# A change to a kernel

A Trainium2 kernel in raw Bass. Each change is traced through the code before it is run; then its result is given, and at the end why.

## The inputs

The reference program's inputs, by name, type and shape:

~~~text
L0_attn_x: float32 [4, 1024, 128]
L0_attn_norm_w: float32 [128]
L0_attn_in_proj_w: float32 [512, 128]
L0_attn_conv_w: float32 [256, 4]
L0_attn_conv_b: float32 [256]
L0_attn_x_proj_w: float32 [48, 256]
L0_attn_dt_proj_w: float32 [256, 16]
L0_attn_dt_proj_b: float32 [256]
L0_attn_A_log: float32 [256, 16]
L0_attn_D: float32 [256]
L0_attn_out_proj_w: float32 [128, 256]
L0_attn_norm_f_w: float32 [128]
L0_ffn_W1: float32 [8, 128, 512]
L0_ffn_b1: float32 [8, 512]
L0_ffn_W2: float32 [8, 512, 128]
L0_ffn_b2: float32 [8, 128]
L0_ffn_gate_W: float32 [128, 8]
L0_ffn_shared_W: float32 [128, 128]
L0_ffn_shared_b: float32 [128]
L0_ffn_gamma: float32 [128]
L0_ffn_beta: float32 [128]
L1_attn_Wq: float32 [16, 128, 8]
L1_attn_bq: float32 [16, 8]
L1_attn_Wk: float32 [16, 128, 8]
L1_attn_bk: float32 [16, 8]
L1_attn_Wv: float32 [16, 128, 8]
L1_attn_bv: float32 [16, 8]
L1_attn_Wo: float32 [128, 128]
L1_attn_bo: float32 [128]
L1_ffn_router_w: float32 [128, 64]
L1_ffn_w1: float32 [64, 128, 128]
L1_ffn_w2: float32 [64, 64, 128]
~~~

## The kernel

This version passes the check below. Parts that the changes do not touch are left out, as marked.

~~~python
from contextlib import ExitStack
import numpy as np
import concourse.bass as bass
from concourse import mybir
F32 = mybir.dt.float32
F32R = mybir.dt.float32r
BF16 = mybir.dt.bfloat16
I32 = mybir.dt.int32
U32 = mybir.dt.uint32
ALU = mybir.AluOpType
ACT = mybir.ActivationFunctionType
AX = mybir.AxisListType
# ... lines 13 to 16 left out
CH = 512
# ... lines 18 to 20 left out
def chunk(tile, i, n=CH):
    return tile[:, bass.ds(i * n, n)]
# ... lines 23 to 30 left out
def past(i, n=2):
    return not (isinstance(i, int) and i < n)
D_IN = 256
NST = 16
RANK = 16
TAPS = 4
RING = 4
# ... lines 38 to 43 left out
def filled(keep, done):
    return 16 * sum(s is done for _, s in zero_fills(keep))
def mamba_front(nc, io, keep):
    XN, U, DT, G, XT = keep["XN"], keep["U"], keep["DT"], keep["G"], keep["XT"]
    with ExitStack() as ctx:
        sb = lambda n, s, d=F32: ctx.enter_context(nc.sbuf_tensor("a_" + n, s, d))
        sem = lambda n: ctx.enter_context(nc.semaphore(n))
        bank = lambda n: ctx.enter_context(nc.psum_tensor(n, [P, CH], F32))
# ... lines 52 to 160 left out
        def _(act):
            nc.scalar.preload_act_table_set(LN_EXP)
            act.wait_ge(s_zero, 4)
            def square(i, k):
                if past(i):
                    act.wait_ge(s_ms, i - 1)
                nc.scalar.activation(SQ[:, k, :], chunk(XT, i), ACT.Square).then_inc(s_sq, 1)
            def inverse(i, k):
                act.wait_ge(s_ms, i + 1)
                if past(i):
# ... lines 171 to 174 left out
            def branch(b, h):
                for c in range(2):
                    act.wait_ge(s_xps, b * 4 + h * 2 + c + 1)
                    nc.scalar.activation(XB[:, c, bass.ds(b * pad + TAPS - 1 + h * CH, CH)], ps_x[c][:],
                                         ACT.Copy).then_inc(s_xb, 1)
# ... lines 180 to 194 left out
            nc.scalar.activation(dt_full[:].rearrange("p c n -> p (c n)"), ps_bc[0][:], ACT.Copy).then_inc(s_wc, 1)
# ... lines 196 to 202 left out
            def exps(i, k):
                act.wait_ge(s_bcps, i + 1)
                nc.scalar.activation(chunk(G, i), ps_bc[k][:], ACT.Copy).then_inc(s_hi, 1)
                for c in range(2):
                    act.wait_ge(s_dtps, i * 2 + c + 1)
                    if past(i):
# ... lines 209 to 213 left out
                for c in range(2):
                    act.wait_ge(s_e, i * 2 + c + 1)
                    if past(i):
# ... lines 217 to 220 left out
        def _(dve):
# ... lines 222 to 224 left out
            def normed(i, k):
                dve.wait_ge(s_r, i + 1)
                nc.vector.scalar_tensor_tensor(out=chunk(XN, i), in0=chunk(XT, i), scalar=norm_w[:, 0:1],
# ... lines 228 to 241 left out
                                                                 in1=out, op0=ALU.mult, op1=ALU.add)
                        ins.then_inc(s_cv if k == TAPS - 1 else s_tap, 1)
            dve.wait_ge(s_x[0], 16)
            normed(0, 0)
            normed(1, 1)
            dve.wait_ge(s_zero, 4 + 2 * BATCH)
            for b in range(1, BATCH):
                dve.wait_ge(s_x[b], 16)
                for h in range(2):
                    normed(b * 2 + h, h)
                    conv(b - 1, h)
            for h in range(2):
                conv(BATCH - 1, h)
            def add_ln(i, k):
                for c in range(2):
                    dve.wait_ge(s_l, i * 2 + c + 1)
                    dve.wait_ge(s_t2, i * 2 + c + 1)
                    nc.vector.tensor_tensor(chunk2(DT, c, i), chunk2(DT, c, i), L[:, k, c, :], ALU.add).then_inc(s_c, 1)
            def softplus(i, k):
                dve.wait_ge(s_hi, i + 1)
                nc.vector.scalar_tensor_tensor(out=chunk(G, i), in0=chunk(G, i).bitcast(F32), scalar=low[:, 0:1],
                                               in1=ps_bc[k][:], op0=ALU.mult, op1=ALU.add).then_inc(s_g, 1)
                for c in range(2):
                    dve.wait_ge(s_abs, i * 2 + c + 1)
                    nc.vector.tensor_scalar(chunk2(DT, c, i), ps_dt[k][c][:], dt_b[:, c:c + 1], 0.0,
                                            ALU.add, ALU.max).then_inc(s_rel, 1)
                for c in range(2):
                    dve.wait_ge(s_e, i * 2 + c + 1)
                    if past(i):
                        dve.wait_ge(s_t2, i * 2 + c - 3)
                    nc.vector.tensor_scalar(W[:, k, c, :], E[:, k, c, :], 1.0, -1.0, ALU.add, ALU.add).then_inc(s_t, 1)
                if past(i, 1):
                    add_ln(i - 1, 1 - k)
            dve.wait_ge(s_low, 4)
            twos(dve, NCH, softplus)
            add_ln(NCH - 1, 1)
        @block.tensor
        def _(pe):
            pe.wait_ge(s_zero, 3)
            def mean_square(i, k):
                pe.wait_ge(s_sq, i + 1)
                if past(i):
                    pe.wait_ge(s_lnr, i - 1)
                nc.tensor.matmul(ps_rms[k][:], ones[:], SQ[:, k, :], start=True, stop=True).then_inc(s_ms, 1)
            def x_branch(i):
                pe.wait_ge(s_xn, i + 1)
                for c in range(2):
                    if past(i, 1):
                        pe.wait_ge(s_xb, i * 2 + c - 1)
                    nc.tensor.matmul(ps_x[c][:], in_w[:, c * P:(c + 1) * P], chunk(XN, i),
                                     start=True, stop=True).then_inc(s_xps, 1)
            mean_square(0, 0)
            mean_square(1, 1)
            pe.wait_ge(s_w, 16 * 7)
            x_branch(0)
            with pe.Fori(1, NCH // 2) as j:
                for k in range(2):
                    mean_square(j * 2 + k, k)
                    x_branch(j * 2 + k - 1)
            x_branch(NCH - 1)
            for c in range(2):
                mm = nc.tensor.matmul(ps_bc[0][:, c * D_IN:(c + 1) * D_IN], xp_dt[:, c * P:(c + 1) * P], dt_w[:], start=True, stop=True)
            mm.then_inc(s_wp, 1)
            pe.wait_ge(s_wc, 1)
            pe.wait_ge(s_xp, 16 * 4)
            pe.wait_ge(s_xb, 2 * NCH)
            def x_proj(i, k):
                pe.wait_ge(s_u, i * 2 + 2)
                if past(i):
                    pe.wait_ge(s_g, i - 1)
                for c in range(2):
                    mm = nc.tensor.matmul(ps_bc[k][:], xp_bc[:, c, :], chunk2(U, c, i), start=c == 0, stop=c == 1)
                mm.then_inc(s_bcps, 1)
                for c in range(2):
                    if past(i):
                        pe.wait_ge(s_rel, i * 2 + c - 3)
                    for d in range(2):
                        mm = nc.tensor.matmul(ps_dt[k][c][:], dt_full[:, d, c * P:(c + 1) * P], chunk2(U, d, i), start=d == 0, stop=d == 1)
                    mm.then_inc(s_dtps, 1)
            twos(pe, NCH, x_proj)
# ... lines 322 to 329 stand in the diff
        sem = lambda n: ctx.enter_context(nc.semaphore(n))
        bank = lambda n: ctx.enter_context(nc.psum_tensor(n, [P, CH], F32))
        sel = sb("sel", [P, 2 * NST, P], F32R)
        ident, selw = keep["ident"], keep["selw"]
        A = sb("A", [P, 2, NST])
        Dw = sb("D", [P, 2])
        DU = sb("DU", [P, 2, 2, CH])
        dA = sb("dA", [P, 2, 2, CH])
        H = sb("H", [P, RING, 2, CH])
        B_sb = keep["X1"][:, RING * CH:(RING + 2) * CH].rearrange("p (k n) -> p k n", n=CH)
        inp = keep["X1"][:, (RING + 2) * CH:(RING + 4) * CH].rearrange("p (k n) -> p k n", n=CH)
        HC = sb("HC", [P, RING, 2, CH])
        diag = sb("diag", [P, 2, P])
        C_sb = keep["X1"][:, 0:RING * CH].rearrange("p (k n) -> p k n", n=CH)
        last = sb("last", [P, 2, NST])
        ps_in = [ctx.enter_context(nc.psum_tensor(f"ps_in{k}", [P, 2, CH], F32)) for k in range(2)]
        ps_b = [ps_in[k][:, 1, :] for k in range(2)]
        ps_c, ps_m = bank("ps_c"), bank("ps_m")
        ps_y = [bank(f"ps_y{c}") for c in range(2)]
        s_w = sem("s_weights")
        s_sel = sem("s_sel")
        s_a = sem("s_A")
        s_b = sem("s_b_spread")
        s_c = sem("s_c_spread")
        s_da = sem("s_decay")
        s_cs = sem("s_c_copied")
        s_du = sem("s_dt_u")
        s_in = sem("s_input")
        s_h = sem("s_state")
        s_hl = sem("s_state_saved")
        s_hc = sem("s_c_times_state")
        s_y = sem("s_y_added")
        s_out = sem("s_y_out")
        s_own = sem("s_own_step")
        s_zt = sem("s_zero_rows")
        zero = keep["X1"][:, T:T + ZERO]
        s_m, s_mc, s_mi = sem("s_b_spread_early"), sem("s_b_copied"), sem("s_input_by_pool")
        keep["used"] += [s_w, s_sel, s_a, s_b, s_c, s_da, s_cs, s_du, s_in, s_h, s_hl, s_hc, s_y, s_out, s_own, s_m, s_mc, s_mi, s_zt]
        ctx.enter_context(nc.allow_non_contiguous_dma(reason="small per-feature vectors"))
        block = ctx.enter_context(nc.Block())
        @block.sync
        def _(sp):
            sp.dma_start(A[:], io["A_log"].rearrange("(c p) n -> p c n", p=P)).then_inc(s_w, 16)
            sp.dma_start(Dw[:], io["D"].rearrange("(c p) -> p c", p=P)).then_inc(s_w, 16)
            for dst, src in zip(keep["back_w"], (io["in_wT"][:, D_IN:2 * D_IN], io["out_wT"].rearrange("(c p) n -> p c n", p=P),
                                                 io["norm_f_w"].rearrange("(p a) -> p a", a=1))):
                sp.dma_start(dst[:], src).then_inc(keep["s_kw"], 16)
            sp.wait_ge(s_zt, 1)
            for rows, done in zero_fills(keep):
                n, width = rows.shape
                sp.dma_start(rows.rearrange("(p a) n -> p (a n)", p=P), zero[:, 0:n // P * width]).then_inc(done, 16)
        @block.gpsimd
        def _(pool):
            nc.gpsimd.memset(zero, 0.0).then_inc(s_zt, 1)
            def times_c(i, g):
                pool.wait_ge(s_cs, i * N + g + 1)
                pool.wait_ge(s_h, i * 2 * N + 2 * g + 2)
                if past(i, 1) or g >= RING:
# ... lines 388 to 402 stand in the diff
                for h in range(2):
                    chunk_of(b, h)
        @block.scalar
        def _(act):
            nc.scalar.preload_act_table_set(LN_EXP)
            act.wait_ge(s_w, 32)
            nc.scalar.activation(A[:], A[:], ACT.Exp).then_inc(s_a, 1)
            act.wait_ge(s_a, 2)
            def save(g):
                nc.scalar.activation(last[:, :, g], H[:, g % RING, :, CH - 1], ACT.Copy).then_inc(s_hl, 1)
            def y_out(i):
                for c in (1, 0):
# ... lines 415 to 431 stand in the diff
                            save(g - 2)
                        elif h == 1 and g < 2:
                            save(N - 2 + g)
                        else:
                            act.sem_inc(s_own, 1)
                    for c in (1, 0):
                        out = (ps_in[k][:] if g in BY_POOL else dA[:, k])[:, c, :]
                        nc.scalar.activation(out, chunk2(DT, c, i), ACT.Exp,
                                             scale=A[:, c, g:g + 1]).then_inc(s_da, 1)
                    act.wait_ge(s_c, i * N + g + 1)
                    if past(i, 1) or g >= RING:
# ... lines 443 to 449 stand in the diff
            chunk_of(0, 1)
            with act.Fori(1, BATCH) as b:
                for h in range(2):
                    chunk_of(b, h)
            y_out(NCH - 1)
        @block.vector
        def _(dve):
            for q in range(4):
                nc.vector.tensor_copy(sel[:, :, q * 32:(q + 1) * 32], selw[:]).then_inc(s_sel, 1)
            dve.wait_ge(s_a, 1)
            nc.vector.tensor_scalar(A[:], A[:], -1.0, None, ALU.mult).then_inc(s_a, 1)
            dve.wait_ge(s_w, 32)
            for c in range(2):
                nc.vector.tensor_scalar(diag[:, c, :], ident[:], Dw[:, c:c + 1], None, ALU.mult).then_inc(s_sel, 1)
            def chunk_of(b, h):
                i = b * 2 + h
                both = lambda a: a[:, :, bass.ds(i * CH, CH)]
                nc.vector.tensor_tensor(DU[:, h], both(DT), both(U), ALU.mult).then_inc(s_du, 1)
                def input_of(g):
                    k = g % 2
                    dve.wait_ge(s_b, i * ND + by_dve(g) + 1)
                    if g == 0:
                        dve.wait_ge(s_du, i + 1)
                    if past(i, 1) or g >= 2:
                        dve.wait_ge(s_h, i * 2 * N + 2 * (g - 1))
                    nc.vector.tensor_tensor(ps_in[k][:], DU[:, h], row_wide(ps_b[k], 2), ALU.mult).then_inc(s_in, 1)
                def state(g, c):
                    k = g % 2
                    n = i * 2 * N + 2 * g
                    decay, new = dA[:, k], ps_in[k][:]
                    if g in BY_POOL:
# ... lines 481 to 487 stand in the diff
                            dve.wait_ge(s_hl, b * N + g - RING + 1)
                        elif h == 1 and g < RING:
                            dve.wait_ge(s_hl, b * N + N - RING + 1 + g)
                    dve.wait_ge(s_da, n + 2 - c)
                    if past(i, 1) or g >= RING:
                        dve.wait_ge(s_hc, n + 2 - c - 2 * RING)
                    nc.vector.tensor_tensor_scan(H[:, g % RING, c, :], decay[:, c, :], new[:, c, :],
                                                 last[:, c, g:g + 1] if h else 0.0, ALU.mult, ALU.add).then_inc(s_h, 1)
                input_of(0)
                for g in range(N):
                    state(g, 1)
                    if g + 1 < N and g + 1 not in BY_POOL:
                        input_of(g + 1)
                    state(g, 0)
            chunk_of(0, 0)
            chunk_of(0, 1)
            with dve.Fori(1, BATCH) as b:
                for h in range(2):
                    chunk_of(b, h)
        @block.tensor
        def _(pe):
            pe.wait_ge(s_sel, 6)
            def spread(i, g):
                k = g % 2
                if past(i, 1) or g >= 2:
                    pe.wait_ge(s_h, i * 2 * N + 2 * (g - 2) + 1)
                if g not in BY_POOL:
                    nc.tensor.matmul(ps_b[k], sel[:, g, :], chunk(G, i), start=True, stop=True).then_inc(s_b, 1)
# ... lines 516 to 525 stand in the diff
                        nc.tensor.matmul(ps_y[c][:], diag[:, c, :], chunk2(U, c, i), start=False, stop=False, skip_group_check=True)
                for c in (1, 0):
                    pe.wait_ge(s_hc, i * 2 * N + 2 * g + 2 - c)
                    if g == 0 and past(i, 1):
                        pe.wait_ge(s_out, i * 2 - c)
                    nc.tensor.matmul(ps_y[c][:], ident[:], HC[:, g % RING, c, :], start=g == 0, stop=g == N - 1,
                                     skip_group_check=True).then_inc(s_y, 1)
            def chunk_of(i, last):
                for g in range(N):
                    if g + 2 < N:
# ... lines 536 to 551 stand in the diff
                chunk_of(i, False)
            chunk_of(NCH - 1, True)
            add(NCH - 1, N - 1)
def mamba_back(nc, io, keep):
    XN, U, XT, X1 = keep["XN"], keep["U"], keep["XT"], keep["X1"]
    ones, ident, eps = keep["ones"], keep["ident"], keep["eps"]
    with ExitStack() as ctx:
        sb = lambda n, s, d=F32: ctx.enter_context(nc.sbuf_tensor("k_" + n, s, d))
        def sem(n):
            keep["used_too"].append(ctx.enter_context(nc.semaphore("k_" + n)))
            return keep["used_too"][-1]
        banks = lambda n: [ctx.enter_context(nc.psum_tensor(f"k_{n}{k}", [P, CH], F32)) for k in range(2)]
        z_w, out_w, norm_w = keep["back_w"]
        s_w = keep["s_kw"]
        centre = sb("centre", [P, P])
        SZ = sb("SZ", [P, 2, T])
        SQ = sb("SQ", [P, 2, CH])
        R = sb("R", [P, 2, CH])
        SQ2 = sb("SQ2", [P, 2, CH])
        R2 = sb("R2", [P, 2, CH])
        ps_o, ps_m, ps_c, ps_v = banks("ps_o"), banks("ps_m"), banks("ps_c"), banks("ps_v")
        ps_z = (ps_c, ps_v)
        s_z, s_sz, s_g, s_ce, s_o, s_t, s_sq, s_m = (sem(n) for n in (
            "z_psum", "silu_z", "gated", "centring", "out_psum", "out", "squares", "mean_square"))
        s_ln, s_r, s_n, s_x, s_c, s_q2, s_v, s_l2, s_r2, s_f = (sem(n) for n in (
            "ln", "inv_rms", "rms_normed", "x_added", "centred", "squares2", "variance", "ln2", "inv_std", "x1"))
        ctx.enter_context(nc.allow_non_contiguous_dma(reason="small per-feature vectors"))
        block = ctx.enter_context(nc.Block())
        def pipeline(*stages):
            for step in range(NCH + 4):
                for lag, stage in stages:
                    if 0 <= step - lag < NCH:
                        stage(step - lag, (step - lag) % 2)
        @block.gpsimd
        def _(pool):
            for used in keep["used"]:
                pool.sem_clear(used)
        @block.scalar
        def _(act):
            nc.scalar.preload_act_table(ACT.Silu)
            def silu(i, k):
                for c in range(2):
                    act.wait_ge(s_z, i * 2 + c + 1)
                    nc.scalar.activation(chunk2(SZ, c, i), ps_z[k][c][:], ACT.Silu).then_inc(s_sz, 1)
            twos(act, NCH, silu)
            nc.scalar.preload_act_table_set(LN_EXP)
            def squares(i, k):
                act.wait_ge(s_t, i + 1)
                if i >= 2:
                    act.wait_ge(s_m, i - 1)
                nc.scalar.activation(SQ[:, k, :], chunk(X1, i), ACT.Square).then_inc(s_sq, 1)
            def inv_rms(i, k):
                act.wait_ge(s_m, i + 1)
                if i >= 2:
                    act.wait_ge(s_n, i - 1)
                nc.scalar.activation(R[:, k, :], ps_m[k][:], ACT.Ln, bias=eps[:, 0:1]).then_inc(s_ln, 1)
                act.wait_ge(s_ln, i + 1)
                nc.scalar.activation(R[:, k, :], R[:, k, :], ACT.Exp, scale=-0.5).then_inc(s_r, 1)
            def squares2(i, k):
                act.wait_ge(s_c, i + 1)
                if i >= 2:
                    act.wait_ge(s_v, i - 1)
                nc.scalar.activation(SQ2[:, k, :], ps_c[k][:], ACT.Square).then_inc(s_q2, 1)
            def inv_std(i, k):
                act.wait_ge(s_v, i + 1)
                if i >= 2:
                    act.wait_ge(s_f, i - 1)
                nc.scalar.activation(R2[:, k, :], ps_v[k][:], ACT.Ln, bias=eps[:, 0:1]).then_inc(s_l2, 1)
                act.wait_ge(s_l2, i + 1)
                nc.scalar.activation(R2[:, k, :], R2[:, k, :], ACT.Exp, scale=-0.5).then_inc(s_r2, 1)
            pipeline((1, squares), (2, inv_rms), (3, squares2), (4, inv_std))
        @block.vector
        def _(dve):
            nc.vector.tensor_tensor(centre[:], ident[:], ones[:], ALU.subtract).then_inc(s_ce, 1)
            with dve.Fori(0, NCH) as i:
                for c in range(2):
                    dve.wait_ge(s_sz, i * 2 + c + 1)
                    nc.vector.tensor_tensor(chunk2(U, c, i), chunk2(U, c, i), chunk2(SZ, c, i), ALU.mult).then_inc(s_g, 1)
            dve.wait_ge(s_w, 48)
            def residual(i, k):
                dve.wait_ge(s_o, i + 1)
                nc.vector.tensor_tensor(chunk(X1, i), ps_o[k][:], chunk(XT, i), ALU.add).then_inc(s_t, 1)
            def rms_norm(i, k):
                dve.wait_ge(s_r, i + 1)
                dve.wait_ge(s_sq, i + 1)
                nc.vector.scalar_tensor_tensor(out=chunk(X1, i), in0=chunk(X1, i), scalar=norm_w[:, 0:1],
                                               in1=R[:, k, :], op0=ALU.mult, op1=ALU.mult).then_inc(s_n, 1)
                dve.wait_ge(s_n, i + 1)
                nc.vector.tensor_tensor(chunk(X1, i), chunk(X1, i), chunk(XT, i), ALU.add).then_inc(s_x, 1)
            def layer_norm(i, k):
                dve.wait_ge(s_r2, i + 1)
                nc.vector.tensor_tensor(chunk(X1, i), ps_c[k][:], R2[:, k, :], ALU.mult).then_inc(s_f, 1)
            pipeline((2, rms_norm), (0, residual), (4, layer_norm))
        @block.tensor
        def _(pe):
            pe.wait_ge(s_w, 48)
            def z_proj(i, k):
                for c in range(2):
                    if past(i):
                        pe.wait_ge(s_sz, i * 2 + c - 3)
                    nc.tensor.matmul(ps_z[k][c][:], z_w[:, c * P:(c + 1) * P], chunk(XN, i), start=True, stop=True).then_inc(s_z, 1)
# ... lines 653 to 661 left out
            def mean_square(i, k):
# ... lines 663 to 665 left out
                nc.tensor.matmul(ps_m[k][:], ones[:], SQ[:, k, :], start=True, stop=True).then_inc(s_m, 1)
            def centred(i, k):
# ... lines 668 to 670 left out
                nc.tensor.matmul(ps_c[k][:], centre[:], chunk(X1, i), start=True, stop=True).then_inc(s_c, 1)
# ... lines 672 to 677 left out
def mamba(nc, io, keep):
    with ExitStack() as ctx:
        sb = lambda n, s, d=F32: ctx.enter_context(nc.sbuf_tensor("m_" + n, s, d))
        own = dict(keep, used=[], back_w=(sb("z_w", [P, D_IN]), sb("out_w", [P, 2, P]), sb("norm_f_w", [P, 1])), XT=sb("XT", [P, T]), XN=sb("XN", [P, T]), U=sb("U", [P, 2, T]))
        with ExitStack() as inner:
            sb = lambda n, s, d=F32: inner.enter_context(nc.sbuf_tensor("m_" + n, s, d))
            own.update(DT=sb("DT", [P, 2, T]), G=sb("G", [P, T], F32R), selw=sb("selw", [P, 2 * NST, P // 4]))
# ... lines 685 to 687 left out
NT = T // P
# ... lines 689 to 699 left out
FIRSTB = [sum(n for _, _, n in QUADS[:q]) for q in range(NQ + 1)]
# ... lines 701 to 712 left out
def row_wide(ap, n):
    return ap.unsqueeze(1).broadcast_to([ap.shape[0], n, ap.shape[1]])
# ... lines 715 to 719 left out
def ffn(nc, io, keep):
# ... lines 721 to 723 left out
    with ExitStack() as ctx:
# ... lines 725 to 728 left out
        bank = lambda n: ctx.enter_context(nc.psum_tensor("f_" + n, [P, CH], F32))
# ... lines 730 to 773 left out
        XT = sb("XT", [P, 2, CH])
# ... lines 775 to 786 left out
        s_l, s_gelu, s_x1t, s_rt, s_d, s_exp, s_m, s_rk = (sem(n) for n in (
# ... lines 788 to 892 left out
        def _(act):
            nc.scalar.preload_act_table_set(LN_EXP)
            for i in range(NCH):
                act.wait_ge(s_tr, i + 1)
                nc.scalar.activation(X1t[:, i * PER:(i + 1) * PER, :].rearrange("p t n -> p (t n)"), ps_t[i % 2][:], ACT.Copy).then_inc(s_x1t, 1)
# ... lines 898 to 932 left out
            for i in range(NCH):
                act.wait_ge(s_x2, i + 1)
                nc.scalar.activation(chunk(X2, i), ps_t[i % 2][:], ACT.Copy).then_inc(s_x2c, 1)
        @block.vector
        def _(dve):
# ... lines 938 to 966 left out
            nc.vector.tensor_tensor(M[:].rearrange("p (e t) -> p t e", t=NT), oh[:, 0], oh[:, 1], ALU.add).then_inc(s_m, 1)
# ... lines 968 to 972 left out
            for g, (lo, hi) in enumerate(GROUPS):
                also(nc.vector.tensor_tensor(more[:, g], wide(seen[:, :, hi - 1], KMAX), row_wide(steps[:], E0), ALU.is_gt))
# ... lines 975 to 988 left out
            for g in range(NGR):
                also(nc.vector.tensor_tensor(ended[:, first:first + GBLK[g], :], row_wide(ends[0:1, g * E0:(g + 1) * E0], GBLK[g]),
# ... lines 991 to 1004 left out
            for i in range(NCH):
                dve.wait_ge(s_sh, i + 1)
                nc.vector.tensor_tensor(ACC[:, i * PER:(i + 1) * PER, :], ps_y[i % 2][:].rearrange("p (t n) -> p t n", n=P),
                                        row_wide(sh_b[:], PER), ALU.add).then_inc(s_shb, 1)
# ... lines 1009 to 1047 left out
            def combine(i):
# ... lines 1049 to 1052 left out
                mark(nc.vector.tensor_tensor(X1t[:, part, :], X1t[:, part, :], row_wide(beta[:], PER), ALU.add))
# ... lines 1054 to 1089 left out
            for q in range(NQ):
# ... lines 1091 to 1094 left out
                elif q == BESIDE + 1:
                    variance(0, combine(1))
                elif q == BESIDE + 2:
                    residual(0)
                elif q == BESIDE + 3:
                    normalise(0)
                elif q == NQ - 1:
                    variance(1, combine(5))
                elif q >= NQ - 4:
# ... lines 1104 to 1112 left out
        def _(pe):
# ... lines 1114 to 1124 left out
            pe.wait_ge(s_m, 1)
# ... lines 1126 to 1239 left out
def attn_project(nc, io, keep, dram):
    X2, Vt, Q, K = keep["X2"], keep["Vt"], keep["Q"], keep["K"]
    with ExitStack() as ctx:
        sb = lambda n, s, d=F32: ctx.enter_context(nc.sbuf_tensor("p_" + n, s, d))
        sem = lambda n: ctx.enter_context(nc.semaphore("p_" + n))
        bank = lambda n: ctx.enter_context(nc.psum_tensor("p_" + n, [P, CH], F32))
# ... lines 1246 to 1271 left out
        def _(pool):
            nc.gpsimd.memset(zero[:], 0.0).then_inc(s_z, 1)
            for i in range(NCH):
                if i >= 2:
                    pool.wait_ge(s_v, i - 1)
                nc.gpsimd.tensor_copy(stage[:, i % 2, :], chunk(X2, i)).then_inc(s_st, 1)
# ... lines 1278 to 1284 left out
        def _(act):
            act.wait_ge(s_w, 16 * 6)
            def split(i, k):
# ... lines 1288 to 1292 left out
                for x in range(2):
                    act.wait_ge(s_r, i * 2 + x + 1)
                    nc.scalar.activation(parts[:, i % RQ, x, 1, :], rest[:, k, x, :], ACT.Copy).then_inc(s_p1, 1)
# ... lines 1296 to 1301 left out
            for i in range(NCH):
                split(i, i % 2)
                if i in HEADS_AT:
                    heads(HEADS_AT.index(i))
        @block.vector
        def _(dve):
# ... lines 1308 to 1312 left out
            def split(i, k):
# ... lines 1314 to 1318 left out
                nc.vector.tensor_tensor(Vt[:, bass.ds(i * PER, PER), :], ps_v[k][:].rearrange("p (t n) -> p t n", n=P),
                                        row_wide(v_b, PER), ALU.add).then_inc(s_vt, 1)
# ... lines 1321 to 1324 left out
        def _(pe):
            pe.wait_ge(s_w, 16 * 6)
            def project(i, k):
                for x in range(2):
                    if past(i):
                        pe.wait_ge(s_r, i * 2 + x - 3)
                    nc.tensor.matmul(ps[k][x][:], w[x], chunk(X2, i), start=True, stop=True).then_inc(s_ps, 1)
                pe.wait_ge(s_st, i + 1)
                if past(i):
# ... lines 1334 to 1375 left out
def use_of(gi, kind, i=0):
    return BEGIN[gi] + [u[:2] for u in USES[gi]].index((kind, i))
# ... lines 1378 to 1387 left out
def pair_use(gi, n):
    return 2 * (gi * NB + n) + 2 * sum(at <= (gi, n) for at in TURNS)
# ... lines 1390 to 1393 left out
def attend_and_route(nc, io, keep, dram, slots):
    Vt, CX, ident, Q, K, s_ld = keep["Vt"], keep["CX"], keep["ident"], keep["Q"], keep["K"], keep["s_ld"]
    X, XM, ex, oh, w2 = keep["X2t"], keep["XM"], keep["over"], keep["oh"], keep["w2"]
    with ExitStack() as ctx:
        sb = lambda n, s, d=F32: ctx.enter_context(nc.sbuf_tensor("t_" + n, s, d))
        sem = lambda n: ctx.enter_context(nc.semaphore("t_" + n))
        bank = lambda n, m=1: ctx.enter_context(nc.psum_tensor("t_" + n, [P, m * CH], F32))
# ... lines 1401 to 1443 left out
        s_m, s_mb = sem("mask_f32"), sem("mask")
# ... lines 1445 to 1462 left out
        def _(sp):
# ... lines 1464 to 1476 left out
            for gi in range(TG):
# ... lines 1478 to 1484 left out
                elif g == 1:
# ... lines 1486 to 1492 left out
        def _(pool):
            nc.gpsimd.memset(VG[:].rearrange("p k t n -> p (k t n)"), 0.0).then_inc(s_m, 1)
            nc.gpsimd.memset(maskf[:], 0.0).then_inc(s_m, 1)
            pool.wait_ge(s_m, 2)
            nc.gpsimd.affine_select(out=maskf[:], in_=maskf[:], compare_op=ALU.is_ge, fill=NEG, base=0,
                                    pattern=[[-1, P]], channel_multiplier=1).then_inc(s_m, 1)
            nc.gpsimd.memset(VG[:].rearrange("p k t (j n) -> p (k t j) n", n=VW)[:, :, DK:DK + 1], 1.0).then_inc(s_m, 1)
            pool.wait_ge(s_m, 4)
# ... lines 1501 to 1510 left out
            nc.gpsimd.iota(iota_i, pattern=[[0, QTR], [1, E1]], base=0, channel_multiplier=0).then_inc(s_m, 1)
            nc.gpsimd.iota(dest_i, pattern=[[P * TOPK, NT], [1, TOPK]], base=-BEYOND, channel_multiplier=TOPK).then_inc(s_m, 1)
            nc.gpsimd.memset(trif, 1.0).then_inc(s_m, 1)
            pool.wait_ge(s_m, 7)
            nc.gpsimd.affine_select(out=trif, in_=trif, compare_op=ALU.is_gt, fill=0.0, base=0,
                                    pattern=[[1, P]], channel_multiplier=-1).then_inc(s_m, 1)
# ... lines 1517 to 1541 left out
            for gi in range(TG):
                for n, (c, kt, r) in enumerate(BLOCKS):
                    if n == 2 and gi + 1 < TG:
                        v_group(gi + 1)
                    if n == 5 and gi % NG == 1:
# ... lines 1547 to 1549 left out
                        nc.gpsimd.tensor_tensor(rows, rows, row_wide(bo[:], QTR), ALU.add).then_inc(s_bo, 1)
# ... lines 1551 to 1572 left out
        def _(act):
# ... lines 1574 to 1576 left out
            def context(gi, c):
# ... lines 1578 to 1580 left out
                nc.scalar.activation(CT[:, c, :], ps_c[:], ACT.Copy).then_inc(s_ev, 1)
            def turned(q, k):
                for p in range(2):
# ... lines 1584 to 1586 left out
                    elif q:
                        act.wait_ge(s_p1, route_use(q - 1, "logits") + 1)
                    nc.scalar.activation(CXT[:, p, :], ps_s[p][:, 0:CH], ACT.Copy).then_inc(s_exp, 1)
# ... lines 1590 to 1599 left out
            for gi in range(TG):
                q = gi // NG - 1
                for n, (c, kt, r) in enumerate(BLOCKS):
                    wd = CH - r * P
                    if q >= 0 and (gi % NG, n) in TURN:
                        turned(q, TURN.index((gi % NG, n)))
# ... lines 1606 to 1625 left out
        def _(dve):
            dve.sem_inc(s_mx, BANKS1)
            dve.sem_inc(s_mp, 1)
            dve.wait_ge(s_m, 3)
# ... lines 1630 to 1790 left out
            dve.wait_ge(s_m, 8)
# ... lines 1792 to 1802 left out
            for gi in range(TG):
# ... lines 1804 to 1809 left out
                for k, (kind, i, n, _) in enumerate(USES[gi]):
# ... lines 1811 to 1816 left out
                    elif kind == "max":
                        parts(gi + 1, use)
                    elif kind == "context":
                        divide(gi - i, i, use)
                    elif kind == "out":
# ... lines 1822 to 1824 left out
                    elif kind == "logits":
                        logits_copy(q, use, 0, QTR)
                        beside = choose(q, 0, QTR)
                    elif i == 0:
# ... lines 1829 to 1860 left out
        def _(pe):
# ... lines 1862 to 1946 left out
            for gi in range(TG):
# ... lines 1948 to 1950 left out
                for n in range(NB):
                    if q >= 0 and (g, n) in TURN:
                        for p in range(2):
                            turn_rows(q, TURN.index((g, n)), p)
                    for x in range(4):
                        if x < 2:
                            scores(gi, n, x)
                        elif x == 2 and gi * NB + n >= LAG:
                            product((gi * NB + n - LAG) // NB, (n - LAG) % NB)
                        for k, (kind, i, *when) in enumerate(USES[gi]):
# ... lines 1961 to 1965 left out
                            elif kind == "max":
                                turn_max(gi + 1, use)
                            elif kind == "context":
                                turn_context(gi - i, i, use)
                            elif kind == "out":
                                project(q, i, use)
                            elif kind == "logits":
# ... lines 1973 to 2002 left out
def moe_experts(nc, io, keep, slots, out4, last_rows):
    ident, w1, w2, over, overT = keep["ident"], keep["w1"], keep["w2"], keep["over"], keep["overT"]
    RX = 4
    with ExitStack() as ctx:
        sb = lambda n, s, d=F32: ctx.enter_context(nc.sbuf_tensor("e_" + n, s, d))
        sem = lambda n: ctx.enter_context(nc.semaphore("e_" + n))
        bank = lambda n: ctx.enter_context(nc.psum_tensor("e_" + n, [P, CH], F32))
# ... lines 2010 to 2041 left out
        def _(sp):
            def load(i, r):
                if past(i, RX):
# ... lines 2045 to 2062 left out
        def _(act):
            nc.scalar.preload_act_table(ACT.Silu)
            def x_copy(i, k):
                act.wait_ge(s_x, i + 1)
                if past(i):
                    act.wait_ge(s_u, i - 1)
                nc.scalar.activation(xT[:, k, :], ps_x[k][:], ACT.Copy).then_inc(s_xc, 1)
            def silu(i, k):
                act.wait_ge(s_u, i + 1)
                if past(i):
# ... lines 2073 to 2075 left out
            def h_copy(i, k):
                act.wait_ge(s_t, i + 1)
                if past(i):
                    act.wait_ge(s_y, i - 1)
                nc.scalar.activation(HT[:, k].rearrange("p c n -> p (c n)"), ps_t[k][:, 0:GE // 2 * P], ACT.Copy).then_inc(s_tc, 1)
            def last_row(i, k):
                act.wait_ge(s_yc, i + 1)
                if past(i):
                    act.wait_ge(s_yl[k], (i - k) * 8)
                nc.scalar.activation(YL[96:P, k, :], ps_y[k][96:P, :], ACT.Copy).then_inc(s_l, 1)
# ... lines 2086 to 2088 left out
            def step(i, k):
# ... lines 2090 to 2093 left out
                if past(i, 1):
# ... lines 2095 to 2098 left out
            for c in range(NT // 2 // PER):
                act.wait_ge(s_ot, c + 1)
                nc.scalar.activation(overT[:, c * PER:(c + 1) * PER, :].rearrange("p t n -> p (t n)"), ps_x[c % 2][:], ACT.Copy).then_inc(s_oc, 1)
# ... lines 2102 to 2138 left out
        def _(pe):
            pe.wait_ge(keep["s_ew"], 16 * (NGE + 2))
            def turn(i, k, r):
                pe.wait_ge(s_ld[r], (i - r) * (16 // RX) + 16)
                if past(i):
# ... lines 2144 to 2147 left out
            def up(i, k):
                pe.wait_ge(s_xc, i + 1)
                if past(i):
# ... lines 2151 to 2155 left out
            def turn_hidden(i, k):
                pe.wait_ge(s_h, i + 1)
                if past(i):
# ... lines 2159 to 2162 left out
            def down(i, k):
                pe.wait_ge(s_tc, i + 1)
                if past(i):
# ... lines 2166 to 2171 left out
            def step(i, k, r):
                turn(i + 1, 1 - k, (r + 1) % RX)
                up(i, k)
                if past(i, 1):
# ... lines 2176 to 2192 left out
def moe_combine(nc, io, keep, out4, last_rows, out):
    X, XM, ident, overT = keep["X2t"], keep["XM"], keep["ident"], keep["overT"]
    NP = NT // PER
    with ExitStack() as ctx:
# ... lines 2197 to 2199 left out
        last = sb("last", [P, 2, P])
# ... lines 2201 to 2205 left out
        s_ld = [sem(f"rows_loaded{c}") for c in range(NP)]
# ... lines 2207 to 2211 left out
        def _(pool):
            nc.gpsimd.memset(last[:], 0.0).then_inc(s_z, 1)
        @block.sync
        def _(sp):
            sp.wait_ge(s_z, 1)
            for h in range(2):
                sp.dma_start(last[h * E1:(h + 1) * E1, h, :], last_rows).then_inc(s_ll, 16)
            for c in range(NP):
# ... lines 2220 to 2226 left out
        def _(pe):
            pe.wait_ge(s_ll, 32)
            for c in range(NP):
# ... lines 2230 to 2235 left out
                for u in range(PER):
                    t = c * PER + u
                    mm = nc.tensor.matmul(ps[c % 4][:, u * P:(u + 1) * P], overT[:, t // 2, :], last[:, t % 2, :],
# ... lines 2239 to 2330 left out
~~~

## The check

Each version is built for the chip and then run in the instruction-level simulator with its race detector on. The run must end, and the outputs must be finite and agree with the reference within bounds. A version can fail by a data race, a semaphore race, a deadlock, NaN or inf, wrong values, a read of memory that it has not written, or a refusal by the build. The simulator fills memory that was never written with NaN and refuses most reads of bytes that still belong to an earlier tile.

## Change 1, to the kernel above

~~~diff
--- before.py
+++ after.py
@@ -322,8 +322,9 @@
 def mamba_scan(nc, io, keep):
     U, DT, G = keep["U"], keep["DT"], keep["G"]
     N = NST
-    BY_POOL = [g for g in range(N) if g % 4 == 3]
-    by_dve = lambda g: g // 4 * 3 + min(g % 4, 3)
+    BY_POOL = [2, 5, 8, 11, 14]
+    NP = len(BY_POOL)
+    by_dve = lambda g: g - sum(x < g for x in BY_POOL)
     ND = by_dve(N)
     with ExitStack() as ctx:
         sb = lambda n, s, d=F32: ctx.enter_context(nc.sbuf_tensor("s_" + n, s, d))
@@ -388,15 +389,17 @@
                     pool.wait_ge(s_y, i * 2 * N + 2 * (g - RING) + 2)
                 nc.gpsimd.tensor_tensor(HC[:, g % RING], H[:, g % RING], row_wide(C_sb[:, g % RING, :], 2), ALU.mult).then_inc(s_hc, 2)
             def input_of(i, h, g):
-                pool.wait_ge(s_mc, i * len(BY_POOL) + g // 4 + 1)
+                j = BY_POOL.index(g)
+                pool.wait_ge(s_mc, i * NP + j + 1)
                 if g == BY_POOL[0]:
                     pool.wait_ge(s_du, i + 1)
-                nc.gpsimd.tensor_tensor(inp, DU[:, h], row_wide(B_sb[:, g // 4 % 2, :], 2), ALU.mult).then_inc(s_mi, 2)
+                nc.gpsimd.tensor_tensor(inp, DU[:, h], row_wide(B_sb[:, (h * NP + j) % 2, :], 2), ALU.mult).then_inc(s_mi, 2)
             def chunk_of(b, h):
+                input_of(b * 2 + h, h, BY_POOL[0])
                 for g in range(N):
-                    if g + 3 in BY_POOL:
+                    times_c(b * 2 + h, g)
+                    if g in BY_POOL[:-1]:
                         input_of(b * 2 + h, h, g + 3)
-                    times_c(b * 2 + h, g)
             chunk_of(0, 0)
             chunk_of(0, 1)
             with pool.Fori(1, BATCH) as b:
@@ -415,17 +418,17 @@
                     act.wait_ge(s_y, i * 2 * N + 2 * N - c)
                     act.sem_inc(s_own, 1)
                     nc.scalar.activation(chunk2(U, c, i), ps_y[c][:], ACT.Copy).then_inc(s_out, 1)
-            def b_copy(i, g):
-                act.wait_ge(s_m, i * len(BY_POOL) + g // 4 + 1)
-                if past(i, 1) or g >= 8:
-                    act.wait_ge(s_mi, i * 2 * len(BY_POOL) + 2 * (g // 4 - 1))
-                nc.scalar.activation(B_sb[:, g // 4 % 2, :], ps_m[:], ACT.Copy).then_inc(s_mc, 1)
+            def b_copy(i, h, j):
+                act.wait_ge(s_m, i * NP + j + 1)
+                if past(i, 1) or j >= 2:
+                    act.wait_ge(s_mi, 2 * (i * NP + j - 1))
+                nc.scalar.activation(B_sb[:, (h * NP + j) % 2, :], ps_m[:], ACT.Copy).then_inc(s_mc, 1)
             def chunk_of(b, h):
                 i = b * 2 + h
                 for g in range(N):
                     k = g % 2
                     if g == 0:
-                        b_copy(i, BY_POOL[0])
+                        b_copy(i, h, 0)
                     if past(i, 1) or g >= 2:
                         act.wait_ge(s_h, i * 2 * N + 2 * (g - 1))
                         if h == 0 and g >= 2:
@@ -443,7 +446,7 @@
                         act.wait_ge(s_hc, i * 2 * N + 2 * (g - RING + 1))
                     nc.scalar.activation(C_sb[:, g % RING, :], ps_c[:], ACT.Copy).then_inc(s_cs, 1)
                     if g in BY_POOL[:-1]:
-                        b_copy(i, g + 4)
+                        b_copy(i, h, BY_POOL.index(g) + 1)
                     if g == 2 and past(i, 1):
                         y_out(i - 1)
             chunk_of(0, 0)
@@ -481,7 +484,7 @@
                         decay, new = ps_in[k][:], inp
                     if c == 1:
                         if g in BY_POOL:
-                            dve.wait_ge(s_mi, i * 2 * len(BY_POOL) + 2 * (g // 4) + 2)
+                            dve.wait_ge(s_mi, 2 * (i * NP + BY_POOL.index(g) + 1))
                         else:
                             dve.wait_ge(s_in, i * ND + by_dve(g) + 1)
                         if h == 0 and g >= RING:
@@ -516,10 +519,10 @@
                 if past(i, 1) or g >= 1:
                     pe.wait_ge(s_cs, i * N + g)
                 nc.tensor.matmul(ps_c[:], sel[:, N + g, :], chunk(G, i), start=True, stop=True).then_inc(s_c, 1)
-            def spread_early(i, g):
-                if past(i, 1) or g >= 4:
-                    pe.wait_ge(s_mc, i * len(BY_POOL) + g // 4)
-                nc.tensor.matmul(ps_m[:], sel[:, g, :], chunk(G, i), start=True, stop=True).then_inc(s_m, 1)
+            def spread_early(i, j):
+                if past(i, 1) or j >= 1:
+                    pe.wait_ge(s_mc, i * NP + j)
+                nc.tensor.matmul(ps_m[:], sel[:, BY_POOL[j], :], chunk(G, i), start=True, stop=True).then_inc(s_m, 1)
             def add(i, g):
                 if g == N // 2:
                     for c in range(2):
@@ -536,16 +539,16 @@
                         spread(i, g + 2)
                     elif not last:
                         spread(i + 1, g + 2 - N)
-                    if g + 6 in BY_POOL:
-                        spread_early(i, g + 6)
-                    elif g + 6 - N in BY_POOL and not last:
-                        spread_early(i + 1, g + 6 - N)
+                    if g + 5 in BY_POOL[1:]:
+                        spread_early(i, BY_POOL.index(g + 5))
+                    elif g == N - 3 and not last:
+                        spread_early(i + 1, 0)
                     if g > 0:
                         add(i, g - 1)
                     elif past(i, 1):
                         add(i - 1, N - 1)
             spread(0, 0)
-            spread_early(0, BY_POOL[0])
+            spread_early(0, 0)
             spread(0, 1)
             chunk_of(0, False)
             with pe.Fori(1, NCH - 1) as i:
~~~

### Trace

1. The hunks, in order.
 - Constants: `BY_POOL` becomes [2, 5, 8, 11, 14], `NP` = 5, `by_dve(g)` is recounted, and `ND` = 16 − 5 = 11. These feed the counts on `s_b` and `s_in`, and decide which `ps_in[k]` holds a decay.
 - Pool: `input_of` uses j = index in `BY_POOL`, `s_mc`, `s_mi`, and `B_sb` slot `(h * NP + j) % 2`. Its place among the `times_c` calls moves.
 - Scalar: `b_copy(i, h, j)` changes its waits on `s_m` and `s_mi` and its slot. Its calls sit at g = 0 and after g = 2, 5, 8, 11.
 - Vector: the wait on `s_mi` in `state`.
 - Tensor: `spread_early(i, j)` into `ps_m`, its `s_mc` wait, and its places at g = 0, 3, 6, 9, 13.

2. Counts of `s_b` and `s_in`. Does `by_dve` match what is issued? Non-pool g are 0, 1, 3, 4, 6, 7, 9, 10, 12, 13, 15, which is 11. by_dve(3) = 2, by_dve(15) = 10, ND = 11. The matmul is under `if g not in BY_POOL`, and the vector engine issues `input_of(0)` plus `g + 1 not in BY_POOL`. `i * ND + by_dve(g) + 1` is therefore exactly the ordinal of that g. Counts agree.

3. PSUM use of `ps_in`. Formerly pool steps were all odd, so only `ps_in[1]` held decays; now g = 2, 8, 14 put decays in `ps_in[0]`. Can ScalarE overwrite live data or meet another engine in a bank? Each half of `ps_in[k]` is 512 fp32, one bank.
 - For g = 2, ScalarE first waits `s_h >= i*32 + 2`: both scans of g = 0 are done, and these were the last users of `ps_in[0]`. PE writes nothing there for g = 2.
 - `spread(i, 4)` writes `ps_b[0]`, the half 1 bank, after `s_h >= i*32 + 5`, which is state(2, 1). That scan waited for the c = 1 exp. The c = 0 scan may still run, but in the half 0 bank.
 - `input_of(4)` writes both halves after `s_h >= i*32 + 6`, both scans of g = 2.
 - Across the boundary: g = 14 now holds a decay in `ps_in[0]`. `spread(i, 0)` waits `s_h >= 32i - 3`, state(14, 1) of the previous chunk; `input_of(0)` waits 32i − 2, both scans. g = 15 now belongs to VectorE: `spread(i, 1)` waits 32i − 1 and `input_of(1)` waits 32i.
 The Trainium skill's PSUM page says different banks do not collide, and every same-bank pair here is ordered by `s_h`, `s_da`, `s_b` or `s_in`.

4. `B_sb` slots. Let n = 5i + j. With i = 2b + h, n = 10b + 5h + j, so its parity is (5h + j) % 2, the slot both sides use. Chunk 0 uses 0,1,0,1,0; chunk 1 uses 1,0,1,0,1; chunk 2 starts at 0. The alternation never breaks, which an odd NP could have caused with plain j. `b_copy` n waits `s_mi >= 2(n - 1)`, which is input n − 2 complete, since each input adds 2. For i = 0, j = 0, 1 there is no earlier reader. For i = 1, j = 0 the wait is 8, input 3, the last reader of slot 1. The pool reads after `s_mc >= n + 1`.

5. `ps_m`. `spread_early` n waits `s_mc >= n`, so copy n − 1 is done; `b_copy` n waits `s_m >= n + 1`. The PE issue sequence is j = 0 before the chunk, then g = 0, 3, 6, 9 give g + 5 = 5, 8, 11, 14, j = 1..4, and g = 13 gives (i + 1, 0) unless last. That makes 5 per chunk, matching the five copies. No g satisfies both branches: 13 + 5 = 18 is not listed. `sel[:, BY_POOL[j], :]` picks the right B row.

6. The single buffer `inp`. Could the pool overwrite it while a scan reads it? `input_of(i, h, 5)` follows `times_c(i, 2)`, which waits `s_h >= i*32 + 6`, both scans of g = 2. Likewise 8 after 5, 11 after 8, 14 after 11. At a chunk start, `input_of(.., 2)` follows `times_c(.., 15)` of the previous chunk, whose `s_h` wait covers g = 14. The scan waits `s_mi >= 2(5i + idx + 1)`: g = 14 gives 10i + 10, exact. No overlap.

7. `DU`. The pool waits `s_du >= i + 1` at g = 2 and reads `DU[:, h]` up to g = 14. VectorE rewrites that slot two chunks later, having waited in state(14, 1) for the fifth `s_mi` of the earlier chunk. Its own last read, `input_of(15)`, was waited for through `s_in` in state(15, 1). Safe.

8. Is there a cycle of waits? Early trips with i = 0:
 - PE: spread 0, early 0, spread 1, spread 2, early 1, spread 3. Early 1 needs `s_mc >= 1`, ScalarE's first copy, which needs only early 0.
 - ScalarE at g = 2 does its exps and C copy, which needs spread 2, then `b_copy` 1, which needs early 1 issued right after spread 2.
 - Pool: input 0, times_c 0, 1, 2, then input 1, which needs that `b_copy`. State 5 needs input 1; nothing before it does.
 Middle: PE at g = 3 needs state(3, 1) and C copy 4 for spread 5, then early 2 needs `s_mc >= 2`, done at ScalarE g = 2. `b_copy` 2 at ScalarE g = 5 needs early 2 and `s_mi >= 2`, both earlier work.

9. Late trips and the boundary. `b_copy` 4 at ScalarE g = 11 needs early 4 (PE g = 9, after spread 11) and `s_mi >= 6`, input 2, which follows times_c 5. Input 4 follows times_c 11, whose `s_y` wait is add 7, on PE at g = 8. State 14 can then go.
 Next chunk: early (i, 0) at PE g = 13 waits `s_mc >= 5i`, the copy after ScalarE g = 11. `b_copy(i, h, 0)` then waits `s_mi >= 10i - 2`, input 3, already done. The pool's first input waits on this copy and on `s_du`; VectorE reaches `DU` after its own scans, which need no later pool input. Its scan of g = 0 needs times_c(12) of the previous chunk, before the moved `input_of`.
 `y_out(i - 1)` at ScalarE g = 2 needs add(i − 1, 15), which on PE follows spread(i, 2) and early (i, 1). These need C copy 1 and `b_copy` 0, both ahead of `y_out`. Add(i, 0), which needs `s_out`, comes a trip later. No cycle.

10. Legality. The scan for a pool step has decay in PSUM and `inp` in SBUF, one PSUM tensor input as the PSUM page permits for VectorE. The pool touches only `DU`, `B_sb`, `inp`, all SBUF. New names `NP` and `j` are Python integers. `2 * (i * NP + j - 1)` puts the integer at the left of a register expression when i is from a `Fori`; the Trainium skill does not say anything against it, and the value is affine like the others. No allocation grows.

11. Weighing. No fault was met. The riskiest new accesses are ScalarE's decays in `ps_in[0]`, closed by `act.wait_ge(s_h, i * 2 * N + 2 * (g - 1))`, and the reuse of `inp`, closed by `times_c` preceding `input_of`. The odd NP is absorbed by `(h * NP + j) % 2`. Residual doubt lies in the left-out lines and the expression form. The forecast is a pass.

Verdict before the run: it passes the check (chance of passing: 90 in 100).

### Result

The version passed the check. It also gave the right result on a Trainium2 chip.

## Why change 1 passed

A near version deadlocked:

~~~text
DeadlockException: Deadlock detected!
simulate(): machine quiescent with 42 timeline(s) still parked — deadlock:
  core 0 I-1043: parked on SemWait { wait: SyncWait { sync_type: semaphore, id: 164, ant_name: Some("s_c_copied"), wait_mode: sem_ge_imm, wait_value: Some(3), wait_reg: None }, receive_overhead_ns: 8 }
  core 0 I-1535: parked on SemWait { wait: SyncWait { sync_type: semaphore, id: 174, ant_name: Some("s_b_spread_early"), wait_mode: sem_ge_imm, wait_value: Some(2), wait_reg: None }, receive_overhead_ns: 8 }
[cut]
~~~

From that version to this one:

~~~diff
--- before.py
+++ after.py
@@ -446,6 +446,6 @@
                         act.wait_ge(s_hc, i * 2 * N + 2 * (g - RING + 1))
                     nc.scalar.activation(C_sb[:, g % RING, :], ps_c[:], ACT.Copy).then_inc(s_cs, 1)
-                    if g + 1 in BY_POOL[:-1]:
-                        b_copy(i, h, BY_POOL.index(g + 1) + 1)
+                    if g in BY_POOL[:-1]:
+                        b_copy(i, h, BY_POOL.index(g) + 1)
                     if g == 2 and past(i, 1):
                         y_out(i - 1)
@@ -540,6 +540,6 @@
                     elif not last:
                         spread(i + 1, g + 2 - N)
-                    if g + 4 in BY_POOL[1:]:
-                        spread_early(i, BY_POOL.index(g + 4))
+                    if g + 5 in BY_POOL[1:]:
+                        spread_early(i, BY_POOL.index(g + 5))
                     elif g == N - 3 and not last:
                         spread_early(i + 1, 0)
~~~

The place most easily broken is the position of the early B spread on TensorE against the position of `b_copy` on ScalarE. `spread` for step g waits `pe.wait_ge(s_cs, i * N + g)`, so it needs the C copies of all steps below g.

Here `if g + 5 in BY_POOL[1:]` issues early spread 1 at TensorE g = 0, behind spread 2, which needs `s_cs` = 2. ScalarE runs `b_copy` 1 only after its C copy of g = 2, when `s_cs` has three increments coming ahead of it. All that this early spread and spread 2 need of ScalarE is thus earlier work there.

The near version tested `g + 1 in BY_POOL[:-1]` and `g + 4 in BY_POOL[1:]`. In chunk 0 ScalarE then reached `b_copy` 1 at g = 1, before the C copy of g = 2, while TensorE put early spread 1 behind spread 3. Spread 3 needs `s_c_copied` at 3, and `b_copy` 1 needs `s_b_spread_early` at 2: the semaphores and values of the two printed waits, and each of these two needs stands in its queue ahead of the work that the other waits for. The rule, from the code, is that an in-order queue cannot pass a blocked wait. Undoing either move alone would also remove this cycle by the printed waits; that was not run.

The chip result is separate evidence: the right result there.

The trace in hindsight. The forecast was right. Step 8 decided it: "early 1 issued right after spread 2", with `b_copy` 1 behind the C copy of g = 2, is the order the near version lost. Steps 3 to 6 closed the banks, the slot parity and `inp` by counts that recompute. No step's conclusion here is false; in step 10 "The pool touches only" holds for `input_of` alone, since `times_c` also reads `H` and `C_sb` and writes `HC`, none of them in PSUM. Step 10 left open the form `2 * (i * NP + j - 1)` with a loop register; the build and the run settle that it is accepted. Step 11's general doubt about left-out lines is settled for this version too.

To carry over. When work on two queues is moved to other loop trips, list for each moved wait what the other engine must issue first, and check that none of it sits behind that wait, as with `s_cs` and `s_m` here.
